# Transformer block: gated linear attention, then dense and top-2 routed expert MLPs

A Trainium2 kernel in raw Bass, and a series of changes to it. Each change is traced through the code, then its result is given.

The first phase pipelines `NT` token tiles over five engine queues: sync loads `xin` and stores rows, vector normalises, tensor multiplies, scalar applies activations, and gpsimd does powers and additions. Each compute engine's `body` handles tiles i - 1, i - 2 and i - 3, on vector and gpsimd together with tile i, with the first four and the last bodies unrolled and those between in `Fori` loops. Small buffers such as `xin`, `n_sb` and `b_sb` rotate over two or four slots, and counting semaphores release each slot. The second phase runs `step` over `TT` tiles, first dense tiles with expert 0, then routed tiles, while later experts' weights are staged in `stage_u` and `stage_d`, scaled by their absolute maximum and split into high and low fp16 halves. Gathers fetch the token rows, and accumulating scatters add each result to `out`.

## The inputs

The reference program's inputs, by name, type and shape:

~~~text
L0_attn_hidden_states: float32 [4, 1024, 256]
L0_attn_attn_norm_w: float32 [256]
L0_attn_Wq: float32 [256, 128]
L0_attn_Wk: float32 [256, 128]
L0_attn_Wv: float32 [256, 256]
L0_attn_Wg: float32 [256, 256]
L0_attn_Wgk1: float32 [256, 16]
L0_attn_Wgk2: float32 [16, 128]
L0_attn_bgk2: float32 [128]
L0_attn_gnorm_w: float32 [64]
L0_attn_Wo: float32 [256, 256]
L0_attn_mlp_norm_w: float32 [256]
L0_attn_W_gate: float32 [256, 704]
L0_attn_W_up: float32 [256, 704]
L0_attn_W_down: float32 [704, 256]
L0_ffn_norm_scale: float32 [256]
L0_ffn_w_router: float32 [8, 256]
L0_ffn_w_up: float32 [8, 1408, 256]
L0_ffn_w_down: float32 [8, 256, 704]
~~~

## The kernel

This version passes the check below. Parts that the changes do not touch are left out, as marked.

~~~python
from contextlib import ExitStack
import concourse.bass as bass
from concourse import mybir
ALU = mybir.AluOpType
ACT = mybir.ActivationFunctionType
AX = mybir.AxisListType.X
RMAX = bass.bass_isa.ReduceOp.max
F32 = mybir.dt.float32
F32R = mybir.dt.float32r
F16 = mybir.dt.float16
I32 = mybir.dt.int32
P = 128
U = 4
XS = 1024.0
WS = 8192.0
TINY = 1e-12
class Tile:
    def __init__(self, h, q):
        self.h, self.q = h, q
        self.i = h * U + q
    def back(self, k):
        d = (self.q - k) // U
        return Tile(self.h + d if d else self.h, (self.q - k) % U)
def wait(eng, sem, value):
    if isinstance(value, int) and value <= 0:
        return
    eng.wait_ge(sem, value)
def rep(ap, axis, n):
    a = ap.unsqueeze(axis)
    shape = list(a.shape)
    shape[axis] = n
    return a.to_broadcast(shape)
def program(nc, x, wqk, wvg, wgk1t, wgk2, bgk2, gnw, anw, mnw, fnw, wr, wo, wup, wdn, out):
    NTOK, D = x.shape
    NT = NTOK // P
    KD = D // P
    E = wr.shape[2]
    NH, TOPK, CH = 4, 2, 64
    DK, DV = wqk.shape[2] // 2, wvg.shape[2] // 2
    dk, dv = DK // NH, DV // NH
    QSCALE = float(dk) ** -0.5
    GSCALE = 1.0 / 16.0
    BT = 1024 // P
    R = E + 1
    NUP = wup.shape[3]
    HID = NUP // 2
    KH = (HID + P - 1) // P
    HT = HID - (KH - 1) * P
    MT = (NTOK * TOPK + E * (P - 1)) // P
    TT = NT + MT
    NSLOT = MT * P
    SL = [(0, 256), (256, 256), (512, HID - 512)]
    UPH, UPL, DNH, DNL = 0, KD * NUP, 2 * KD * NUP, 2 * KD * NUP + KH * D
    RW = DNL + KH * D
    ROW2 = NTOK + P
    assert KD == 2 and KH == 6 and NT == U * E and P == NH * dk and P == 2 * CH
    rows = nc.dram_tensor("rows", (ROW2 + NTOK, D), F32, kind="Internal").ap()
    meta = nc.dram_tensor("meta", (NSLOT, 2), I32, kind="Internal").ap()
    with ExitStack() as ctx:
        def sb(name, shape, dt=F32):
            return ctx.enter_context(nc.sbuf_tensor(name, shape, dt))
        made = {}
        def sem(name):
            if name not in made:
                made[name] = ctx.enter_context(nc.semaphore(name))
            return made[name]
        bank = [ctx.enter_context(nc.psum_tensor(f"bank{n}", [P, 512], F32)) for n in range(8)]
        ident = sb("ident", [P, P])
        ones = sb("ones", [P, P])
        tri = sb("tri", [P, P])
        fnw_sb = sb("fnw_sb", [P, KD])
        mnw_sb = sb("mnw_sb", [P, KD])
        nabs = sb("nabs", [P, 2, KD])
        nneg = sb("nneg", [P, 2, KD])
        scores = sb("scores", [P, NT, E])
        ids = sb("ids", [P, TT, 2], I32)
        tab = sb("tab", [P, TT, 3])
        etab = sb("etab", [P, TT], I32)
        ext = sb("ext", [P, 3, R])
        pairs = sb("pairs", [P, NT, TOPK, 2], I32)
        slot_i = sb("slot_i", [P, NT, TOPK], I32)
        meta_sb = sb("meta_sb", [P, MT, 2], I32)
        oneh = sb("oneh", [P, MT, E])
        iota_r = sb("iota_r", [P, E])
        ids2 = sb("ids2", [P, TT], I32)
        ptok = sb("ptok", [P, U, TOPK, 2], I32)
        pslot = sb("pslot", [P, U, TOPK], I32)
        stage_u = sb("stage_u", [P, KD, NUP])
        stage_d = sb("stage_d", [P, KH, D])
        xg = sb("xg", [P, U, D])
        idslot = sb("idslot", [P, U, 2], I32)
        tabslot = sb("tabslot", [P, U, 3])
        ysc = sb("ysc", [P, MT])
        xT_h = sb("xT_h", [P, 2, KD, P], F16)
        xT_l = sb("xT_l", [P, 2, KD, P], F16)
        sg = sb("sg", [P, HID])
        hid = sb("hid", [P, HID])
        hT_h = sb("hT_h", [P, KH, P], F16)
        hT_l = sb("hT_l", [P, KH, P], F16)
        yo = sb("yo", [P, U, D])
        pm = sb("pm", [P, KD])
        pmn = sb("pmn", [P, KD])
        pr = sb("pr", [P, 2])
        am = sb("am", [P, 2])
        amg = sb("amg", [P, 2])
# ... lines 106 to 113 left out
        def over(name, shape, dt=F32):
            n = 4
            for s in shape[1:]:
                n *= s
            t = nc.alloc_sbuf_tensor_at(name, shape, dt, offset=place[0])
            place[0] += (n + 31) // 32 * 32
            assert place[0] <= wall0 + R * RW * 2
            return t
        CQ, CK, CV, CR, CO = DK, 2 * DK, 3 * DK, 3 * DK + 2 * DV, 3 * DK + 2 * DV + E
# ... lines 123 to 210 left out
        NCST = 14 + 4 + NH + 8
        def part(r, first, n, p=P):
            return wall[0:p, bass.ds(r, 1), first:first + n].rearrange("p o n -> p (o n)")
        def up_ap(e, lo, k):
            return part(e, (UPH, UPL)[lo] + k * NUP, NUP)
        def dn_ap(e, lo):
            return part(e, (DNH, DNL)[lo], KH * D)
# ... lines 218 to 235 left out
        def phase1_done(eng):
            eng.wait_ge(sem("wo_done"), NT)
            eng.wait_ge(sem("n_ready"), NT)
            eng.wait_ge(sem("og1_ready"), NT)
            eng.wait_ge(sem("base_ready"), NT)
            for s in range(2):
                eng.wait_ge(sem(f"row_out{s}"), 16 * NT // 2)
                eng.wait_ge(sem(f"n_out{s}"), 16 * NT // 2)
                eng.wait_ge(sem(f"base_out{s}"), 16 * NT // 2)
        @block.sync
        def _(sp):
# ... lines 247 to 254 left out
            ):
                sp.dma_start(dst, src).then_inc(wsem, 16)
            sp.dma_start(stage_u[:], wup[0].rearrange("k p n -> p k n")).then_inc(sem("stage_u_in"), 16)
            sp.dma_start(stage_d[:, 0:KH - 1, :], wdn[0, 0:(KH - 1) * P, :].rearrange("(c p) n -> p c n", p=P)).then_inc(sem("stage_d_in"), 16)
            sp.dma_start(stage_d[0:HT, KH - 1, :], wdn[0, (KH - 1) * P:HID, :]).then_inc(sem("stage_d_in"), 16)
            sp.wait_ge(sem("fill_ready"), 1)
            sp.wait_ge(sem("padm"), 2)
            sp.dma_start(rows[NTOK:NTOK + P, :], zrow[:]).then_inc(sem("fill_out"), 16)
            sp.dma_start(meta.rearrange("(j p) c -> p j c", p=P), padm[:]).then_inc(sem("fill_out"), 16)
            def load(t):
                wait(sp, sem("xs_ready"), t.i - U + 1)
                wait(sp, sem("xr_ready"), t.i - U + 1)
                sp.dma_start(xin[:, t.q, :], x[bass.ds(t.i * P, P), :]).then_inc(sem(f"x_in{t.q}"), 16)
            def body(h, q, i):
                l = Tile(h, q)
                if i + 2 < NT:
                    load(l.back(-2))
                if i < NT:
                    sp.wait_ge(sem("xr_ready"), l.i + 1)
                    sp.dma_start(rows[bass.ds(l.i * P, P), :], xr[:, q % 2, :]).then_inc(sem(f"row_out{q % 2}"), 16)
                c = l.back(3)
                if 0 <= i - 3 < NT:
                    sp.wait_ge(sem("n_ready"), c.i + 1)
                    sp.dma_start(rows[bass.ds(c.i * P + ROW2, P), :], n_sb[:, c.q % 2, :]).then_inc(sem(f"n_out{c.q % 2}"), 16)
                    sp.wait_ge(sem("base_ready"), c.i + 1)
                    sp.dma_start(out[bass.ds(c.i * P, P), :], b_sb[:, c.q % 2, :]).then_inc(sem(f"base_out{c.q % 2}"), 16)
            def weights(e):
                sp.wait_ge(sem("up_lo"), 2 * e)
                sp.dma_start(stage_u[:], wup[bass.ds(e, 1), :, :, :].rearrange("o k p n -> p (o k) n")).then_inc(sem("stage_u_in"), 16)
                sp.wait_ge(sem("dn_lo"), e)
                sp.dma_start(stage_d[:, 0:KH - 1, :], wdn[bass.ds(e, 1), 0:(KH - 1) * P, :].rearrange("o (c p) n -> p (o c) n", p=P)).then_inc(sem("stage_d_in"), 16)
                sp.dma_start(stage_d[0:HT, KH - 1, :], wdn[bass.ds(e, 1), (KH - 1) * P:HID, :].rearrange("o p n -> (o p) n")).then_inc(sem("stage_d_in"), 16)
            load(Tile(0, 0))
            load(Tile(0, 1))
            for i in range(U):
                body(0, i, i)
            with sp.Fori(1, NT // U - 1) as h:
                for q in range(U):
                    body(h, q, U + q)
            weights(1)
            for i in range(NT - U, NT + 3):
                body(i // U, i % U, i)
            with sp.Fori(2, R) as e:
                weights(e)
            for q in range(U):
                sp.wait_ge(sem(f"meta_out{q}"), 16 * NT * TOPK // U)
            sp.dma_start(meta_sb[:], meta.rearrange("(j p) c -> p j c", p=P)).then_inc(sem("meta_in"), 16)
        @block.gpsimd
        def _(pool):
            g = nc.gpsimd
            g.memset(ident[:], 0.0).then_inc(sem("cst"), 1)
            g.memset(ones[:], 1.0).then_inc(sem("cst"), 1)
            g.memset(smask[:], 1.0).then_inc(sem("cst"), 1)
            g.memset(hmask[:], 0.0).then_inc(sem("cst"), 1)
            g.memset(keep[:], 1.0).then_inc(sem("cst"), 1)
# ... lines 310 to 314 left out
            g.memset(zrow[:], 0.0).then_inc(sem("fill_ready"), 1)
            g.iota(padm[:, :, 0], pattern=[[0, MT]], base=NTOK, channel_multiplier=1).then_inc(sem("padm"), 1)
            g.memset(padm[:, :, 1], 0).then_inc(sem("padm"), 1)
            pool.wait_ge(sem("padm"), 2)
            pool.wait_ge(sem("fill_ready"), 1)
            pool.wait_ge(sem("cst"), 10)
            g.memset(stage_d[HT:P, KH - 1, :], 0.0).then_inc(sem("cst"), 1)
            pool.wait_ge(sem("cst"), 11)
            g.affine_select(out=ident[:], in_=ident[:], compare_op=ALU.not_equal, fill=1.0, base=0,
# ... lines 324 to 340 left out
            g.iota(iota_r[:], pattern=[[1, E]], base=1, channel_multiplier=0, allow_small_or_imprecise_dtypes=True).then_inc(sem("cst"), 1)
            g.iota(iota_j[:], pattern=[[P, MT]], base=0, channel_multiplier=0, allow_small_or_imprecise_dtypes=True).then_inc(sem("cst"), 1)
            g.iota(ids[:, 0:NT, 0], pattern=[[P, NT]], base=ROW2, channel_multiplier=1).then_inc(sem("cst"), 1)
            g.iota(ids[:, 0:NT, 1], pattern=[[P, NT]], base=0, channel_multiplier=1).then_inc(sem("cst"), 1)
            g.memset(etab[:, 0:NT], 0).then_inc(sem("cst"), 1)
            g.iota(pairs[:, :, :, 0], pattern=[[P, NT], [0, TOPK]], base=0, channel_multiplier=1).then_inc(sem("cst"), 1)
            def allreduce(col):
                g.partition_all_reduce(am[:, col:col + 1], pr[:, col:col + 1], P, RMAX).then_inc(sem("am_up" if col == 0 else "am_dn"), 1)
            def body(h, q, i):
                l = Tile(h, q)
                a, b, c = l.back(1), l.back(2), l.back(3)
                if i < NT:
                    pool.wait_ge(sem("ve_ready"), 2 * l.i + 2)
                    wait(pool, sem("xr_ready"), l.i - 1)
                    g.tensor_tensor(sd[:, q % 2, :], ve[:], half[:, 0:2], ALU.pow).then_inc(sem("sd_ready"), 1)
                if 0 <= i - 1 < NT:
                    pool.wait_ge(sem("qe_ready"), a.i + 1)
                    wait(pool, sem("a_done"), a.i - 1)
                    g.tensor_tensor(qbd[:, a.q % 2, :, :], rep(qe[:, a.q % 2, :], 1, NH), rep(hmask[:], 2, P), ALU.mult).then_inc(sem("qbd_ready"), 1)
                if 0 <= i - 3 < NT:
                    pool.wait_ge(sem("s2e_ready"), c.i + 1)
                    wait(pool, sem("n_ready"), c.i - 1)
                    g.tensor_tensor(r2[:, c.q % 2:c.q % 2 + 1], s2e[:, c.q % 2:c.q % 2 + 1], half[:, 0:1], ALU.pow).then_inc(sem("r2_ready"), 1)
                if 0 <= i - 2 < NT:
                    pool.wait_ge(sem("rh_ready"), b.i + 1)
                    wait(pool, sem("og1_ready"), b.i)
                    g.tensor_tensor(rhp[:], rh[:], half[:], ALU.pow).then_inc(sem("rhp_ready"), 1)
                if i < NT:
                    pool.wait_ge(sem("xn_ready"), l.i + 1)
                    wait(pool, sem("base_ready"), l.i - U + 1)
                    g.tensor_tensor(xs[:, q, :], xin[:, q, :], xn[:, q, :], ALU.add).then_inc(sem("xs_ready"), 1)
                if 0 <= i - 2 < NT:
                    pool.wait_ge(sem("og1_ready"), b.i + 1)
                    wait(pool, sem("t2_done"), b.i - 1)
                    g.tensor_tensor(og[:, b.q % 2, :], og1[:], gs[:, b.q % 2, :], ALU.mult).then_inc(sem("og_ready"), 1)
                if 0 <= i - 3 < NT:
                    pool.wait_ge(sem("x2_ready"), c.i + 1)
                    wait(pool, sem(f"base_out{(c.q + 1) % 2}"), 8 * (c.i - 1 - (c.q + 1) % 2) + 16)
                    g.tensor_tensor(b_sb[:, c.q % 2, :], x2[:, c.q % 2, :], xs[:, c.q, :], ALU.add).then_inc(sem("base_ready"), 1)
            for i in range(U):
                body(0, i, i)
                if i == 1:
                    pool.wait_ge(sem("pr_up"), 1)
                    allreduce(0)
                    pool.wait_ge(sem("pr_dn"), 1)
                    allreduce(1)
            with pool.Fori(1, NT // U) as h:
                for q in range(U):
                    body(h, q, U + q)
            for i in range(NT, NT + 3):
# ... lines 391 to 394 left out
            def step(h, q, i, e=None, more=True):
                t = Tile(h, q)
                w = t.back(4)
                if i == NT:
                    pool.wait_ge(sem("tab_full"), 4)
                add = i >= 4 and i - 4 < TT
                if add:
                    pool.wait_ge(sem("y_ready"), w.i + 1)
                    wait(pool, sem("added"), w.i * 16)
                    g.tensor_copy(idslot[:, q, 1:2], ids2[:, bass.ds(w.i, 1)]).then_inc(sem("sid_ready"), 1)
                if i < TT:
                    wait(pool, sem("xt_done"), t.i - 3)
                    g.tensor_copy(idslot[:, q, 0:1], ids[:, bass.ds(t.i, 1), 0]).then_inc(sem("id_ready"), 1)
                if i < NT:
                    wait(pool, sem(f"meta_out{q}"), h * 16 * TOPK)
                    for k in range(TOPK):
                        g.tensor_copy(ptok[:, q, k, :], pairs[:, bass.ds(t.i, 1), k, :].rearrange("p o c -> p (o c)")).then_inc(sem("pt_ready"), 1)
                        g.tensor_copy(pslot[:, q, k:k + 1], slot_i[:, bass.ds(t.i, 1), k]).then_inc(sem("pt_ready"), 1)
                    pool.wait_ge(sem("pt_ready"), (t.i + 1) * 2 * TOPK)
                if add:
                    pool.wait_ge(sem("sid_ready"), w.i + 1)
                if e is not None and q < 2:
                    pool.wait_ge(sem("pr_up" if q == 0 else "pr_dn"), e + 1)
                if i < TT:
                    pool.wait_ge(sem("id_ready"), t.i + 1)
                    g.tensor_copy(tabslot[:, q, :], tab[:, bass.ds(t.i, 1), :].rearrange("p o c -> p (o c)")).then_inc(sem("tab_ready"), 1)
                    g.indirect_dma_start(out=xg[:, q, :], out_offset=None, in_=rows,
                                         in_offset=bass.IndirectOffsetOnAxis(ap=idslot[:, q, 0:1], axis=0)).then_inc(sem(f"x_gat{q}"), 16)
                if add:
                    g.indirect_dma_start(out=out, out_offset=bass.IndirectOffsetOnAxis(ap=idslot[:, q, 1:2], axis=0),
                                         in_=yo[:, q, :], in_offset=None, bounds_check=NTOK - 1, oob_is_err=False,
                                         compute_op=ALU.add).then_inc(sem("added"), 16)
                if i < NT:
                    for k in range(TOPK):
                        g.indirect_dma_start(out=meta, out_offset=bass.IndirectOffsetOnAxis(ap=pslot[:, q, k:k + 1], axis=0),
                                             in_=ptok[:, q, k, :], in_offset=None).then_inc(sem(f"meta_out{q}"), 16)
                if e is not None and q < 2:
                    allreduce(q)
            run2(pool, step)
            pool.wait_ge(sem("added"), 16 * TT)
        @block.scalar
        def _(act):
# ... lines 437 to 440 left out
            def hi_up(e, k):
                act.wait_ge(sem("fu_ready"), e + 1)
                s.activation(up_ap(e, 0, k), stage_u[:, k, :], ACT.Copy, scale=fu[:, k:k + 1]).then_inc(sem("up_hi"), 1)
            def hi_dn(e):
                act.wait_ge(sem("fd_ready"), e + 1)
                s.activation(dn_ap(e, 0), stage_d[:].rearrange("p c n -> p (c n)"), ACT.Copy, scale=fd[:]).then_inc(sem("dn_hi"), 1)
            def body(h, q, i):
                l = Tile(h, q)
                a, b, c = l.back(1), l.back(2), l.back(3)
                A, B, C = 0 <= i - 1 < NT, 0 <= i - 2 < NT, 0 <= i - 3 < NT
                ap, bp, cp = a.q % 2, b.q % 2, c.q % 2
                if A:
                    act.wait_ge(sem("t1_done"), a.i + 1)
                    wait(act, sem("vg_done"), a.i - 1)
                    s.activation(xh[:, ap].rearrange("p k n -> p (k n)"), bank[0][:, 0:D], ACT.Copy).then_inc(sem("xh_ready"), 1)
                if B:
                    act.wait_ge(sem("kt_done"), b.i + 1)
                    wait(act, sem("m_done"), b.i - 1)
                    s.activation(ken[0:CH, bp, 0, :], bank[4][0:CH, P:2 * P], ACT.Copy).then_inc(sem("ken_ready"), 1)
                    s.activation(ken[CH:P, bp, 1, :], bank[4][CH:P, P:2 * P], ACT.Copy).then_inc(sem("ken_ready"), 1)
                if C:
                    act.wait_ge(sem("t2_done"), c.i + 1)
                    wait(act, sem("wo_done"), c.i)
                    s.activation(oh_[:].rearrange("p k n -> p (k n)"), bank[6][:, 0:D], ACT.Copy).then_inc(sem("oh_ready"), 1)
                if A:
                    act.wait_ge(sem("qk_done"), a.i + 1)
                    s.activation(au[:], bank[1][:, 0:P], ACT.Abs, bias=bgk[:]).then_inc(sem("au_ready"), 1)
                    act.wait_ge(sem("au_ready"), a.i + 1)
                    s.activation(e1[:], au[:], ACT.Exp, scale=-1.0).then_inc(sem("e1_ready"), 1)
                    act.wait_ge(sem("e1_ready"), a.i + 1)
                    wait(act, sem("gl_ready"), a.i)
                    s.activation(le[:], e1[:], ACT.Ln, bias=ones[:, 0:1]).then_inc(sem("le_ready"), 1)
                    act.wait_ge(sem("vg_done"), a.i + 1)
                    wait(act, sem("m_done"), a.i - 1)
                    wait(act, sem("o_done"), a.i - 1)
                    s.activation(v_sb[:, ap, :], bank[2][:, 0:DV], ACT.Copy).then_inc(sem("v_ready"), 1)
                    wait(act, sem("gs1_ready"), a.i)
                    s.activation(eg[:], bank[2][:, DV:2 * DV], ACT.Exp, scale=-1.0).then_inc(sem("eg_ready"), 1)
                if C:
                    act.wait_ge(sem("x2_ready"), c.i + 1)
                    s.activation(sq2[:], x2[:, cp, :], ACT.Square, accum_out=s2[:, cp:cp + 1]).then_inc(sem("s2_ready"), 1)
                if A:
                    act.wait_ge(sem("bs_ready"), a.i + 1)
                    wait(act, sem("st_steps"), 5 * (a.i - 1))
                    s.activation(eb[:, ap, :], bs[:], ACT.Exp, scale=GSCALE).then_inc(sem("eb_ready"), 1)
                    wait(act, sem("ke_ready"), a.i)
                    s.activation(enb[:], bs[:], ACT.Exp, scale=-GSCALE).then_inc(sem("enb_ready"), 1)
                if C:
                    act.wait_ge(sem("r2_ready"), c.i + 1)
                    wait(act, sem(f"n_out{1 - cp}"), 8 * (c.i - 1 - (1 - cp)) + 16)
                    s.activation(n_sb[:, cp, :], x2[:, cp, :], ACT.Copy, scale=r2[:, cp:cp + 1]).then_inc(sem("n_ready"), 1)
                if B:
                    act.wait_ge(sem("o_done"), b.i + 1)
                    wait(act, sem("ss_ready"), b.i)
                    s.activation(sq[:], bank[5][:, 0:DV], ACT.Square).then_inc(sem("sq_ready"), 1)
            for i in range(U):
                body(0, i, i)
                if i == 1:
                    hi_up(0, 0)
                    hi_up(0, 1)
                if i == 2:
                    hi_dn(0)
            with act.Fori(1, NT // U) as h:
                for q in range(U):
                    body(h, q, U + q)
# ... lines 506 to 512 left out
            def step(h, q, i, e=None, more=True):
                t = Tile(h, q)
                u, d = t.back(1), t.back(2)
                if 0 <= i - 2 < TT:
                    act.wait_ge(sem("ht_done"), d.i + 1)
                    wait(act, sem("dn_done"), d.i)
                    s.activation(hT_h[:, 0:4, :].rearrange("p c n -> p (c n)"), bank[5][:], ACT.Copy).then_inc(sem("hth_ready"), 1)
                    s.activation(hT_h[:, 4, :], bank[6][:, 0:P], ACT.Copy).then_inc(sem("hth_ready"), 1)
                    s.activation(hT_h[0:HT, 5, :], bank[6][0:HT, P:2 * P], ACT.Copy).then_inc(sem("hth_ready"), 1)
                if i < TT:
                    act.wait_ge(sem("xt_done"), t.i + 1)
                    wait(act, sem("up_done"), 3 * (t.i - 1))
                    s.activation(xT_h[:, q % 2].rearrange("p k n -> p (k n)"), bank[0][:, 0:D], ACT.Copy, scale=XS).then_inc(sem("xth_ready"), 1)
                if 0 <= i - 1 < TT:
                    act.wait_ge(sem("tab_ready"), u.i + 1)
                    for n, (o, w) in enumerate(SL):
                        act.wait_ge(sem("up_done"), 3 * u.i + n + 1)
                        wait(act, sem("h_ready"), 3 * (u.i - 1) + n + 1)
                        s.activation(sg[:, o:o + w], bank[1 + n][:, 0:w], ACT.Silu, scale=tabslot[:, u.q, 0:1]).then_inc(sem("sg_ready"), 1)
                if e is not None:
                    if q < 2:
                        hi_up(e, q)
                    if q == 2:
                        hi_dn(e)
            run2(act, step)
        @block.vector
        def _(dve):
# ... lines 540 to 555 left out
            dve.wait_ge(sem("cst"), NCST)
            def amax_up(e, n):
                dve.wait_ge(sem("stage_u_in"), (e + 1) * 16)
                v.tensor_reduce(pm[:], stage_u[:], AX, ALU.max, apply_absolute_value=True).then_inc(sem("pm_steps"), 1)
                dve.wait_ge(sem("pm_steps"), 2 * e + 1)
                v.tensor_tensor(pmn[:], pm[:], nabs[:, n, :], ALU.mult).then_inc(sem("pm_steps"), 1)
                dve.wait_ge(sem("pm_steps"), 2 * e + 2)
                v.tensor_reduce(pr[:, 0:1], pmn[:], AX, ALU.max).then_inc(sem("pr_up"), 1)
            def amax_dn(e):
                dve.wait_ge(sem("stage_d_in"), (e + 1) * 32)
                v.tensor_reduce(pr[:, 1:2], stage_d[:].rearrange("p c n -> p (c n)"), AX, ALU.max, apply_absolute_value=True).then_inc(sem("pr_dn"), 1)
            def scale_up(e, nw):
                n = sem("su_steps")
                dve.wait_ge(sem("am_up"), e + 1)
                v.tensor_scalar(amg[:, 0:1], am[:, 0:1], TINY, None, ALU.max).then_inc(n, 1)
                dve.wait_ge(n, 3 * e + 1)
                v.reciprocal(ia[:, 0:1], amg[:, 0:1]).then_inc(n, 1)
                v.tensor_scalar(ext[:, 0, bass.ds(e, 1)], amg[:, 0:1], 1.0 / (WS * XS), None, ALU.mult).then_inc(n, 1)
                dve.wait_ge(n, 3 * e + 3)
                v.tensor_scalar(fu[:], nw[:], ia[:, 0:1], WS, ALU.mult, ALU.mult).then_inc(sem("fu_ready"), 1)
                v.tensor_scalar(ext[:, 1, bass.ds(e, 1)], ia[:, 0:1], 0.5 / (WS * XS), None, ALU.mult).then_inc(sem("kap_ready"), 1)
            def scale_dn(e):
                n = sem("sd_steps")
                dve.wait_ge(sem("am_dn"), e + 1)
                v.tensor_scalar(amg[:, 1:2], am[:, 1:2], TINY, None, ALU.max).then_inc(n, 1)
                dve.wait_ge(n, 4 * e + 1)
                v.reciprocal(ia[:, 1:2], amg[:, 1:2]).then_inc(n, 1)
                v.tensor_tensor(am2[:], amg[:, 0:1], amg[:, 0:1], ALU.mult).then_inc(n, 1)
                dve.wait_ge(n, 4 * e + 3)
                v.tensor_scalar(fd[:], ia[:, 1:2], WS, None, ALU.mult).then_inc(sem("fd_ready"), 1)
                v.tensor_scalar(ext[:, 2, bass.ds(e, 1)], am2[:], amg[:, 1:2], 2.0 / WS, ALU.mult, ALU.mult).then_inc(n, 1)
            def lo_up(e, k):
                dve.wait_ge(sem("up_hi"), 2 * e + k + 1)
                v.scalar_tensor_tensor(up_ap(e, 1, k), stage_u[:, k, :], fu[:, k:k + 1], up_ap(e, 0, k), ALU.mult, ALU.subtract).then_inc(sem("up_lo"), 1)
            def lo_dn(e):
                dve.wait_ge(sem("dn_hi"), e + 1)
                v.scalar_tensor_tensor(dn_ap(e, 1), stage_d[:].rearrange("p c n -> p (c n)"), fd[:], dn_ap(e, 0), ALU.mult, ALU.subtract).then_inc(sem("dn_lo"), 1)
            def low_rows(a):
                ap = a.q % 2
                dve.wait_ge(sem("xh_ready"), a.i + 1)
                v.tensor_tensor(xl[:, ap].rearrange("p k n -> p (k n)"), bank[0][:, 0:D],
                                xh[:, ap].rearrange("p k n -> p (k n)").bitcast(F32), ALU.subtract).then_inc(sem("xl_ready"), 1)
            def body(h, q, i):
                l = Tile(h, q)
                a, b, c = l.back(1), l.back(2), l.back(3)
                A, B, C = 0 <= i - 1 < NT, 0 <= i - 2 < NT, 0 <= i - 3 < NT
                ap, bp, cp = a.q % 2, b.q % 2, c.q % 2
                if i < NT:
                    n = sem("ln_steps")
                    dve.wait_ge(sem(f"x_in{q}"), 16 * h + 16)
                    v.bn_stats(st[:], xin[:, q, :]).then_inc(n, 1)
                    dve.wait_ge(n, 2 * l.i + 1)
                    if A:
# ... lines 609 to 624 left out
                if A:
                    dve.wait_ge(sem("qk_done"), a.i + 1)
                    dve.wait_ge(sem("au_ready"), a.i + 1)
                    v.tensor_scalar(mu[:], bank[1][:, 0:P], bgk[:], 0.0, ALU.add, ALU.min).then_inc(sem("mu_ready"), 1)
                    v.tensor_copy(scores[:, bass.ds(a.i, 1), :].rearrange("p o e -> p (o e)"), bank[1][:, 3 * P:3 * P + E]).then_inc(sem("sc_ready"), 1)
                if B:
                    n = sem("st_steps")
# ... lines 632 to 640 left out
                    v.scalar_tensor_tensor(tst[:], tst[:], eb[:, bp, CH - 1:CH], bank[4][:, dv:2 * dv], ALU.mult, ALU.add).then_inc(n, 1)
                    v.tensor_tensor(fac[:], eb[:, bp, P - 1:P], keep[:, bass.ds(b.i + 1, 1)], ALU.mult).then_inc(n, 1)
                if A:
                    dve.wait_ge(sem("le_ready"), a.i + 1)
# ... lines 645 to 649 left out
                if C:
                    dve.wait_ge(sem("wo_done"), c.i + 1)
                    wait(dve, sem("n_ready"), c.i - 1)
                    wait(dve, sem("base_ready"), c.i - 1)
                    v.tensor_tensor(x2[:, cp, :], bank[7][:, 0:D], xn[:, c.q, :], ALU.add).then_inc(sem("x2_ready"), 1)
                if A:
                    dve.wait_ge(sem("eg_ready"), a.i + 1)
# ... lines 657 to 669 left out
                if C:
                    dve.wait_ge(sem("s2_ready"), c.i + 1)
                    wait(dve, sem("r2_ready"), c.i - 1)
                    v.tensor_scalar(s2e[:, cp:cp + 1], s2[:, cp:cp + 1], 1.0 / D, 1e-6, ALU.mult, ALU.add).then_inc(sem("s2e_ready"), 1)
                if B:
                    dve.wait_ge(sem("sq_ready"), b.i + 1)
                    v.tensor_reduce(ss[:], sq[:].rearrange("p (h e) -> p h e", h=NH), AX, ALU.add).then_inc(sem("ss_ready"), 1)
                    dve.wait_ge(sem("ss_ready"), b.i + 1)
                    wait(dve, sem("rhp_ready"), b.i)
                    v.tensor_scalar(rh[:], ss[:], 1.0 / dv, 1e-6, ALU.mult, ALU.add).then_inc(sem("rh_ready"), 1)
                if i < NT:
                    dve.wait_ge(sem("sd_ready"), l.i + 1)
                    wait(dve, sem("x2_ready"), l.i - U + 1)
                    wait(dve, sem("xs_ready"), l.i - U + 1)
                    v.tensor_scalar(xn[:, q, :], xin[:, q, :], mv[:, q % 2, 0:1], sd[:, q % 2, 0:1], ALU.subtract, ALU.mult).then_inc(sem("xn_ready"), 1)
                    wait(dve, sem("t1_done"), l.i - 1)
                    wait(dve, sem(f"row_out{q % 2}"), 8 * (l.i - q % 2))
                    v.tensor_scalar(xr[:, q % 2, :], xin[:, q, :], mv[:, q % 2, 0:1], sd[:, q % 2, 1:2], ALU.subtract, ALU.mult).then_inc(sem("xr_ready"), 1)
                if B:
                    dve.wait_ge(sem("rhp_ready"), b.i + 1)
# ... lines 690 to 692 left out
            for i in range(U):
                body(0, i, i)
                if i == 0:
                    amax_up(0, 0)
                    amax_dn(0)
                if i == 1:
                    scale_up(0, mnw_sb)
                    scale_dn(0)
                if i == 2:
                    lo_up(0, 0)
                    lo_up(0, 1)
                if i == 3:
                    lo_dn(0)
            with dve.Fori(1, NT // U) as h:
                for q in range(U):
                    body(h, q, U + q)
            for i in range(NT, NT + 3):
                body(i // U, i % U, i)
            rs = [0]
            def link(ins):
                rs[0] += 1
                ins.then_inc(sem("rt_steps"), 1)
                dve.wait_ge(sem("rt_steps"), rs[0])
            flat = lambda t: t[:].rearrange("p t e -> p (t e)")
            dve.wait_ge(sem("sc_ready"), NT)
            def pick(src, m, oh):
                link(v.tensor_reduce(m[:], src[:], AX, ALU.max))
                link(v.tensor_tensor(eqm[:], src[:], rep(m[:], 2, E), ALU.is_equal))
                link(v.scalar_tensor_tensor(key[:], eqm[:], float(-E), rep(iota_e8[:], 1, NT), ALU.mult, ALU.add))
                link(v.tensor_reduce(ix[:], key[:], AX, ALU.min))
                link(v.tensor_tensor(oh[:], rep(ix[:], 2, E), rep(iota_e[:], 1, NT), ALU.is_equal))
            pick(scores, m1, oh1)
# ... lines 725 to 742 left out
            for k, o in enumerate((oh1, oh2)):
                link(v.tensor_tensor(eqm[:], key[:], o[:], ALU.mult))
                link(v.tensor_reduce(slf[:, :, k], eqm[:], AX, ALU.add))
            v.tensor_copy(slot_i[:], slf[:]).then_inc(sem("slots_ready"), 1)
            dve.wait_ge(sem("ex_ready"), 2)
            link(v.tensor_reduce(den[:], ex[:], AX, ALU.add))
            link(v.reciprocal(rden[:], den[:]))
            v.tensor_copy(pairs[:, :, 0, 1].bitcast(F32), rden[:]).then_inc(sem("pair_ready"), 1)
            dve.wait_ge(sem("pair_ready"), 1)
            v.tensor_tensor(pairs[:, :, 1, 1].bitcast(F32), em2[:], rden[:], ALU.mult).then_inc(sem("slots_ready"), 1)
            link(v.tensor_tensor(cmp[:], rep(iota_j[:], 2, E), rep(end[:], 1, MT), ALU.is_ge))
            link(v.tensor_reduce(rj[:], cmp[:], AX, ALU.add))
            link(v.tensor_scalar(rj[:], rj[:], float(E - 1), 1.0, ALU.min, ALU.add))
            v.tensor_copy(etab[:, NT:TT], rj[:]).then_inc(sem("etab_ready"), 1)
            link(v.tensor_tensor(oneh[:], rep(rj[:], 2, E), rep(iota_r[:], 1, MT), ALU.is_equal))
            dve.wait_ge(sem("kap_ready"), 1)
            dve.wait_ge(sem("sd_steps"), 4)
            for n in range(3):
                v.tensor_scalar(tab[:, 0:NT, n], ones[:, 0:NT], ext[:, n, 0:1], None, ALU.mult).then_inc(sem("tab_dense"), 1)
            link(v.tensor_copy(ids2[:, 0:NT], ids[:, 0:NT, 1]))
            amax_up(1, 1)
            phase1_done(dve)
            def step(h, q, i, e=None, more=True):
                t = Tile(h, q)
                u, d, y = t.back(1), t.back(2), t.back(3)
                if i == NT:
                    dve.wait_ge(sem("meta_in"), 16)
                    dve.wait_ge(sem("up_lo"), 2 * R)
                    dve.wait_ge(sem("kap_ready"), R)
                    dve.wait_ge(sem("sd_steps"), 4 * R)
                    prod = stage_u[:, 0, 0:MT * E].rearrange("p (j e) -> p j e", e=E)
                    for n in range(3):
                        link(v.tensor_tensor(prod, oneh[:], rep(ext[:, n, 1:R], 1, MT), ALU.mult))
                        if n < 2:
                            v.tensor_reduce(tab[:, NT:TT, n], prod, AX, ALU.add).then_inc(sem("tab_full"), 1)
                            dve.wait_ge(sem("tab_full"), n + 1)
                        else:
                            link(v.tensor_reduce(ysc[:], prod, AX, ALU.add))
                            v.tensor_tensor(tab[:, NT:TT, 2], ysc[:], meta_sb[:, :, 1].bitcast(F32), ALU.mult).then_inc(sem("tab_full"), 1)
                    v.tensor_copy(ids[:, NT:TT, 0], meta_sb[:, :, 0]).then_inc(sem("tab_full"), 1)
                    link(v.tensor_copy(ids2[:, NT:TT], meta_sb[:, :, 0]))
                if 0 <= i - 2 < TT:
                    for n, (c0, c1, rr_, b_) in enumerate(((0, 4, P, 5), (4, 5, P, 6), (5, 6, HT, 6))):
                        dve.wait_ge(sem("hth_ready"), 3 * d.i + 3)
                        f = 0 if b_ == 5 else (c0 - 4) * P
                        v.tensor_tensor(hT_l[0:rr_, c0:c1, :].rearrange("p c n -> p (c n)"), bank[b_][0:rr_, f:f + (c1 - c0) * P],
                                        hT_h[0:rr_, c0:c1, :].rearrange("p c n -> p (c n)"), ALU.subtract).then_inc(sem("htl_ready"), 1)
                if 0 <= i - 3 < TT:
                    dve.wait_ge(sem("dn_done"), y.i + 1)
                    wait(dve, sem("added"), 16 * (y.i - 1))
                    v.tensor_scalar(yo[:, y.q, :], bank[7][:, 0:D], tabslot[:, y.q, 2:3], None, ALU.mult).then_inc(sem("y_ready"), 1)
                if i < TT:
                    dve.wait_ge(sem("xth_ready"), t.i + 1)
                    v.scalar_tensor_tensor(xT_l[:, q % 2].rearrange("p k n -> p (k n)"), bank[0][:, 0:D], XS,
                                           xT_h[:, q % 2].rearrange("p k n -> p (k n)"), ALU.mult, ALU.subtract).then_inc(sem("xtl_ready"), 1)
                if e is not None:
                    if q == 0:
                        scale_up(e, fnw_sb)
                    if q == 1:
                        scale_dn(e)
                        lo_up(e, 0)
                    if q == 2:
                        lo_up(e, 1)
                    if q == 3:
                        lo_dn(e)
                if 0 <= i - 1 < TT:
                    for n, (o, w) in enumerate(SL):
                        dve.wait_ge(sem("sg_ready"), 3 * u.i + n + 1)
                        wait(dve, sem("ht_done"), u.i)
                        v.scalar_tensor_tensor(hid[:, o:o + w], bank[1 + n][:, w:2 * w], tabslot[:, u.q, 1:2], sg[:, o:o + w],
                                               ALU.mult, ALU.mult).then_inc(sem("h_ready"), 1)
                if e is not None:
                    if q == 0:
                        amax_dn(e)
                    if q == 3 and more:
                        amax_up(e + 1, 1)
            run2(dve, step)
        @block.tensor
        def _(pe):
            m = nc.tensor
            def three(outp, hi, lo, whi, wlo, first, last):
                m.matmul(outp, hi, whi, start=first, stop=False, skip_group_check=True)
                m.matmul(outp, hi, wlo, start=False, stop=False, skip_group_check=True)
                return m.matmul(outp, lo, whi, start=False, stop=last, skip_group_check=True)
# ... lines 827 to 831 left out
            def body(h, q, i):
                l = Tile(h, q)
                a, b, c = l.back(1), l.back(2), l.back(3)
                A, B, C = 0 <= i - 1 < NT, 0 <= i - 2 < NT, 0 <= i - 3 < NT
# ... lines 836 to 906 left out
            m.matmul(bank[4][:, 256:512], ones[:], ohs[:].rearrange("p t e -> p (t e)"), start=True, stop=True).then_inc(sem("px_done"), 1)
            pe.wait_ge(sem("up_lo"), 2)
            pe.wait_ge(sem("dn_lo"), 1)
            def step(h, q, i, e=None, more=True):
                t = Tile(h, q)
                u, d = t.back(1), t.back(2)
                if 0 <= i - 2 < TT:
                    pe.wait_ge(sem("h_ready"), 3 * d.i + 3)
                    wait(pe, sem("htl_ready"), 3 * d.i)
                    for c in range(KH):
                        w = P if c < KH - 1 else HT
                        ins = m.transpose(bank[5 + c // 4][0:w, (c % 4) * P:(c % 4 + 1) * P], hid[:, c * P:c * P + w], ident[:])
                    ins.then_inc(sem("ht_done"), 1)
                if i < TT:
                    pe.wait_ge(sem(f"x_gat{q}"), 16 * h + 16)
                    wait(pe, sem("xtl_ready"), t.i)
                    for k in range(KD):
                        ins = m.transpose(bank[0][:, k * P:(k + 1) * P], xg[:, q, k * P:(k + 1) * P], ident[:])
                    ins.then_inc(sem("xt_done"), 1)
                if i == NT + 1:
                    pe.wait_ge(sem("up_lo"), 2 * R)
                    pe.wait_ge(sem("dn_lo"), R)
                    pe.wait_ge(sem("etab_ready"), 1)
                if 0 <= i - 1 < TT:
                    r = pe.value_load(etab[0:1, bass.ds(u.i, 1)], min_val=0, max_val=R - 1)
                    pe.wait_ge(sem("xtl_ready"), u.i + 1)
                    for n, (o, w) in enumerate(SL):
                        wait(pe, sem("h_ready"), 3 * (u.i - 1) + n + 1)
                        for k in range(KD):
                            xhi, xlo = xT_h[:, u.q % 2, k, :], xT_l[:, u.q % 2, k, :]
                            ins = three(bank[1 + n][:, 0:2 * w], xhi, xlo, part(r, UPH + k * NUP + 2 * o, 2 * w), part(r, UPL + k * NUP + 2 * o, 2 * w),
                                        k == 0, k == KD - 1)
                        ins.then_inc(sem("up_done"), 1)
                if 0 <= i - 2 < TT:
                    r = pe.value_load(etab[0:1, bass.ds(d.i, 1)], min_val=0, max_val=R - 1)
                    pe.wait_ge(sem("htl_ready"), 3 * d.i + 3)
                    wait(pe, sem("y_ready"), d.i)
                    for c in range(KH):
                        w = P if c < KH - 1 else HT
                        ins = three(bank[7][:, 0:D], hT_h[0:w, c, :], hT_l[0:w, c, :], part(r, DNH + c * D, D, w), part(r, DNL + c * D, D, w),
                                    c == 0, c == KH - 1)
                    ins.then_inc(sem("dn_done"), 1)
            run2(pe, step)
def kernel(**inputs):
# ... lines 951 to 955 left out
    B, T, D = x.shape
    chunks = lambda w: np.ascontiguousarray(w.reshape(D // P, P, w.shape[-1]))
    column = lambda w: np.ascontiguousarray(w.reshape(-1, P).T)
    H = a["attn_W_gate"].shape[1]
# ... lines 960 to 979 left out
    args = [nc.dram_tensor(f"in_{k}", v.shape, mybir.dt.from_np(v.dtype), kind="ExternalInput").ap() for k, v in arrays.items()]
    args.append(nc.dram_tensor("out_x", (B * T, D), F32, kind="ExternalOutput").ap())
# ... lines 982 to 985 left out
~~~

## The check

Each version is built for the chip and then run in the instruction-level simulator with its race detector on. The run must end, and the outputs must be finite and agree with the reference within bounds. A version can fail by a data race (a PSUM bank conflict among them), a semaphore race, a deadlock, NaN or inf, wrong values, a read of memory that it has not written, or a refusal by the build. The simulator fills memory that was never written with NaN and refuses most reads of bytes that still belong to an earlier tile.

## Change 1, to the kernel above

~~~diff
--- before.py
+++ after.py
@@ -74,7 +74,7 @@
         nneg = sb("nneg", [P, 2, KD])
         scores = sb("scores", [P, NT, E])
         ids = sb("ids", [P, TT, 2], I32)
-        tab = sb("tab", [P, TT, 3])
+        tab = sb("tab", [P, TT, 4])
         etab = sb("etab", [P, TT], I32)
         ext = sb("ext", [P, 3, R])
         pairs = sb("pairs", [P, NT, TOPK, 2], I32)
@@ -89,8 +89,7 @@
         stage_d = sb("stage_d", [P, KH, D])
         xg = sb("xg", [P, U, D])
         idslot = sb("idslot", [P, U, 2], I32)
-        tabslot = sb("tabslot", [P, U, 3])
-        ysc = sb("ysc", [P, MT])
+        tabslot = sb("tabslot", [P, U, 4])
         xT_h = sb("xT_h", [P, 2, KD, P], F16)
         xT_l = sb("xT_l", [P, 2, KD, P], F16)
         sg = sb("sg", [P, HID])
@@ -278,12 +277,6 @@
                     sp.dma_start(rows[bass.ds(c.i * P + ROW2, P), :], n_sb[:, c.q % 2, :]).then_inc(sem(f"n_out{c.q % 2}"), 16)
                     sp.wait_ge(sem("base_ready"), c.i + 1)
                     sp.dma_start(out[bass.ds(c.i * P, P), :], b_sb[:, c.q % 2, :]).then_inc(sem(f"base_out{c.q % 2}"), 16)
-            def weights(e):
-                sp.wait_ge(sem("up_lo"), 2 * e)
-                sp.dma_start(stage_u[:], wup[bass.ds(e, 1), :, :, :].rearrange("o k p n -> p (o k) n")).then_inc(sem("stage_u_in"), 16)
-                sp.wait_ge(sem("dn_lo"), e)
-                sp.dma_start(stage_d[:, 0:KH - 1, :], wdn[bass.ds(e, 1), 0:(KH - 1) * P, :].rearrange("o (c p) n -> p (o c) n", p=P)).then_inc(sem("stage_d_in"), 16)
-                sp.dma_start(stage_d[0:HT, KH - 1, :], wdn[bass.ds(e, 1), (KH - 1) * P:HID, :].rearrange("o p n -> (o p) n")).then_inc(sem("stage_d_in"), 16)
             load(Tile(0, 0))
             load(Tile(0, 1))
             for i in range(U):
@@ -291,10 +284,15 @@
             with sp.Fori(1, NT // U - 1) as h:
                 for q in range(U):
                     body(h, q, U + q)
-            weights(1)
             for i in range(NT - U, NT + 3):
                 body(i // U, i % U, i)
-            with sp.Fori(2, R) as e:
+            def weights(e):
+                sp.wait_ge(sem("up_lo"), 2 * e)
+                sp.dma_start(stage_u[:], wup[bass.ds(e, 1), :, :, :].rearrange("o k p n -> p (o k) n")).then_inc(sem("stage_u_in"), 16)
+                sp.wait_ge(sem("dn_lo"), e)
+                sp.dma_start(stage_d[:, 0:KH - 1, :], wdn[bass.ds(e, 1), 0:(KH - 1) * P, :].rearrange("o (c p) n -> p (o c) n", p=P)).then_inc(sem("stage_d_in"), 16)
+                sp.dma_start(stage_d[0:HT, KH - 1, :], wdn[bass.ds(e, 1), (KH - 1) * P:HID, :].rearrange("o p n -> (o p) n")).then_inc(sem("stage_d_in"), 16)
+            with sp.Fori(1, R) as e:
                 weights(e)
             for q in range(U):
                 sp.wait_ge(sem(f"meta_out{q}"), 16 * NT * TOPK // U)
@@ -375,7 +373,7 @@
                     g.tensor_tensor(og[:, b.q % 2, :], og1[:], gs[:, b.q % 2, :], ALU.mult).then_inc(sem("og_ready"), 1)
                 if 0 <= i - 3 < NT:
                     pool.wait_ge(sem("x2_ready"), c.i + 1)
-                    wait(pool, sem(f"base_out{(c.q + 1) % 2}"), 8 * (c.i - 1 - (c.q + 1) % 2) + 16)
+                    wait(pool, sem(f"base_out{c.q % 2}"), 8 * (c.i - c.q % 2))
                     g.tensor_tensor(b_sb[:, c.q % 2, :], x2[:, c.q % 2, :], xs[:, c.q, :], ALU.add).then_inc(sem("base_ready"), 1)
             for i in range(U):
                 body(0, i, i)
@@ -487,7 +485,7 @@
                     s.activation(enb[:], bs[:], ACT.Exp, scale=-GSCALE).then_inc(sem("enb_ready"), 1)
                 if C:
                     act.wait_ge(sem("r2_ready"), c.i + 1)
-                    wait(act, sem(f"n_out{1 - cp}"), 8 * (c.i - 1 - (1 - cp)) + 16)
+                    wait(act, sem(f"n_out{cp}"), 8 * (c.i - cp))
                     s.activation(n_sb[:, cp, :], x2[:, cp, :], ACT.Copy, scale=r2[:, cp:cp + 1]).then_inc(sem("n_ready"), 1)
                 if B:
                     act.wait_ge(sem("o_done"), b.i + 1)
@@ -703,6 +701,7 @@
                     lo_up(0, 1)
                 if i == 3:
                     lo_dn(0)
+                    amax_up(1, 1)
             with dve.Fori(1, NT // U) as h:
                 for q in range(U):
                     body(h, q, U + q)
@@ -760,7 +759,6 @@
             for n in range(3):
                 v.tensor_scalar(tab[:, 0:NT, n], ones[:, 0:NT], ext[:, n, 0:1], None, ALU.mult).then_inc(sem("tab_dense"), 1)
             link(v.tensor_copy(ids2[:, 0:NT], ids[:, 0:NT, 1]))
-            amax_up(1, 1)
             phase1_done(dve)
             def step(h, q, i, e=None, more=True):
                 t = Tile(h, q)
@@ -777,8 +775,8 @@
                             v.tensor_reduce(tab[:, NT:TT, n], prod, AX, ALU.add).then_inc(sem("tab_full"), 1)
                             dve.wait_ge(sem("tab_full"), n + 1)
                         else:
-                            link(v.tensor_reduce(ysc[:], prod, AX, ALU.add))
-                            v.tensor_tensor(tab[:, NT:TT, 2], ysc[:], meta_sb[:, :, 1].bitcast(F32), ALU.mult).then_inc(sem("tab_full"), 1)
+                            link(v.tensor_reduce(tab[:, NT:TT, 3], prod, AX, ALU.add))
+                            v.tensor_tensor(tab[:, NT:TT, 2], tab[:, NT:TT, 3], meta_sb[:, :, 1].bitcast(F32), ALU.mult).then_inc(sem("tab_full"), 1)
                     v.tensor_copy(ids[:, NT:TT, 0], meta_sb[:, :, 0]).then_inc(sem("tab_full"), 1)
                     link(v.tensor_copy(ids2[:, NT:TT], meta_sb[:, :, 0]))
                 if 0 <= i - 2 < TT:
~~~

The change gives `tab` and `tabslot` a fourth column in place of `ysc`, moves `weights(1)` after the sync tail and `amax_up(1, 1)` into the vector prologue, and re-indexes the `base_out` and `n_out` waits. Two things are to be checked: whether `amax_up(1, 1)` can get its `stage_u_in` count without later vector work, and whether every `tab` element copied into `tabslot` has been written.

`amax_up(1, 1)` opens with `dve.wait_ge(sem("stage_u_in"), (e + 1) * 16)`, a threshold of 32. Expert 0's load supplies 16. The other 16 come from `weights(1)`, which sync now issues behind all its phase-one bodies. In the body of tile 4 sync stops at `sp.wait_ge(sem("xr_ready"), l.i + 1)`, a count of 5. Vector adds one to `xr_ready` per body, so bodies 0 to 3 bring it to 4. `amax_up(1, 1)` stands at `i == 3`, ahead of vector's loop. Vector holds at 16 of 32 and sync at 4 of 5, each needing an instruction queued behind the other's wait: a deadlock.

`tabslot` is a second fault. The `tab_dense` loop, `for n in range(3)`, fills columns 0 to 2 of rows `0:NT`, and the reduction into column 3 covers `NT:TT`. The `tabslot` copy reads four columns, so a dense tile takes an element outside both writes. That copy is in `step`, behind gpsimd's phase-one bodies, whose body 4 already needs `xn_ready` from the halted vector queue.

Verdict: it deadlocks.

Result: the version deadlocked.

~~~text
DeadlockException: Deadlock detected!
simulate(): machine quiescent with 10 timeline(s) still parked — deadlock:
  Core 0: SP waits for DVE, DVE waits for SP.
  The program has branches, so an instruction said to be still to come may never run.
  Core 0: SP is stuck at I-9905 (FusedRegOps, just before kernel.py:273): xr_ready (Sem107) is 4 and must be >= 5. DVE I-2737 (TensorScalarPtr, kernel.py:685) would add 1, but comes 58 instructions after I-2611, where DVE is stuck; 3 more instructions would add to it.
  Core 0: DVE is stuck at I-2611 (TensorReduce, kernel.py:557): stage_u_in (Sem101) is 16 and must be >= 32. SP I-390 (DMACopy, kernel.py:291) would add 16, but comes 64 instructions after I-9905, where SP is stuck.
[cut]
~~~

## Change 2, to the kernel above

~~~diff
--- before.py
+++ after.py
@@ -375,7 +375,7 @@
                     g.tensor_tensor(og[:, b.q % 2, :], og1[:], gs[:, b.q % 2, :], ALU.mult).then_inc(sem("og_ready"), 1)
                 if 0 <= i - 3 < NT:
                     pool.wait_ge(sem("x2_ready"), c.i + 1)
-                    wait(pool, sem(f"base_out{(c.q + 1) % 2}"), 8 * (c.i - 1 - (c.q + 1) % 2) + 16)
+                    wait(pool, sem(f"base_out{c.q % 2}"), 8 * (c.i - c.q % 2))
                     g.tensor_tensor(b_sb[:, c.q % 2, :], x2[:, c.q % 2, :], xs[:, c.q, :], ALU.add).then_inc(sem("base_ready"), 1)
             for i in range(U):
                 body(0, i, i)
~~~

The change makes the gpsimd wait before writing `b_sb` use the `base_out` semaphore of the tile's own parity instead of the other parity, with a matching count. Two things are to be checked: whether the new count covers the store that last read the `b_sb` slot being overwritten, and whether each `base_out` semaphore has at most one store outstanding, so that its count identifies a finished store.

With `U` = 4, slot `c.q % 2` is the parity p of `c.i`. Slot p was last read by sync's `out` store for tile c.i - 2, and each such store adds 16 to `base_out{p}`. The stores of that parity before tile c.i number (c.i - p) / 2, worth 8 * (c.i - p), exactly the threshold. Tile 4 asks 32, for tiles 0 and 2; tile 5 asks 32, for tiles 1 and 3. Tiles 0 and 1 ask 0, their slots being unused. The addition into `b_sb` therefore follows the whole increment of the store that read its slot.

Sync's store for tile c.i waits for `base_ready` at c.i + 1, an increment attached to the addition behind this wait, so it cannot add to the count early. The addition for tile c.i - 2 waited for every store of that parity through c.i - 4, so one store per semaphore is outstanding. The Trainium skill's DMA page says only the full 16 marks landed data, and here no younger store can fill it. The awaited store needs `base_ready` only at c.i - 1, already supplied.

Verdict: it passes the check.

Result: the version passed the check.

## Change 3, to the kernel above

~~~diff
--- before.py
+++ after.py
@@ -291,10 +291,15 @@
             with sp.Fori(1, NT // U - 1) as h:
                 for q in range(U):
                     body(h, q, U + q)
-            weights(1)
             for i in range(NT - U, NT + 3):
                 body(i // U, i % U, i)
-            with sp.Fori(2, R) as e:
+            def weights(e):
+                sp.wait_ge(sem("up_lo"), 2 * e)
+                sp.dma_start(stage_u[:], wup[bass.ds(e, 1), :, :, :].rearrange("o k p n -> p (o k) n")).then_inc(sem("stage_u_in"), 16)
+                sp.wait_ge(sem("dn_lo"), e)
+                sp.dma_start(stage_d[:, 0:KH - 1, :], wdn[bass.ds(e, 1), 0:(KH - 1) * P, :].rearrange("o (c p) n -> p (o c) n", p=P)).then_inc(sem("stage_d_in"), 16)
+                sp.dma_start(stage_d[0:HT, KH - 1, :], wdn[bass.ds(e, 1), (KH - 1) * P:HID, :].rearrange("o p n -> (o p) n")).then_inc(sem("stage_d_in"), 16)
+            with sp.Fori(1, R) as e:
                 weights(e)
             for q in range(U):
                 sp.wait_ge(sem(f"meta_out{q}"), 16 * NT * TOPK // U)
~~~

The change redefines `weights` after the sync engine's phase-one tail and issues expert 1's load there, in a loop that now starts at 1. Two things are to be checked: whether the tail can finish without anything that waits for expert 1's `stage_u_in` or `stage_d_in`, and whether the `up_lo` and `dn_lo` waits in `weights` protect the staging buffers for every `e` in the loop.

Sync's tail bodies wait for `xs_ready`, `xr_ready`, `n_ready` and `base_ready`, none above `NT`. Vector's `amax_up(1, 1)`, which wants `stage_u_in` at 32, stands after its last phase-one body, and `amax_dn(1)`, which wants `stage_d_in` at 64, is in `step`. Scalar's `hi_up` for expert 1 and gpsimd's `pr_up` wait for it are in `step` too. The tail's counts are thus reached with expert 0's load alone. `weights(1)` then passes on `up_lo` 2 and `dn_lo` 1, which vector's prologue supplies.

`stage_u` is read for expert e - 1 by `amax_up`, `hi_up` and `lo_up`. The reduction leads through `pr_up`, `am_up` and `fu_ready` to `hi_up`; `lo_up` waits for `up_hi` and adds to `up_lo`, two per expert. A count of `2 * e` therefore lies behind every reader. For `stage_d` the chain is `pr_dn`, `am_dn`, `fd_ready`, `dn_hi`, `dn_lo`, one per expert, and the wait is for `e`. Both hold for `e` from 1 to R - 1.

Verdict: it passes the check.

Result: the version passed the check.

## Change 4, on top of change 2

~~~diff
--- before.py
+++ after.py
@@ -487,7 +487,7 @@
                     s.activation(enb[:], bs[:], ACT.Exp, scale=-GSCALE).then_inc(sem("enb_ready"), 1)
                 if C:
                     act.wait_ge(sem("r2_ready"), c.i + 1)
-                    wait(act, sem(f"n_out{1 - cp}"), 8 * (c.i - 1 - (1 - cp)) + 16)
+                    wait(act, sem(f"n_out{cp}"), 8 * (c.i - cp))
                     s.activation(n_sb[:, cp, :], x2[:, cp, :], ACT.Copy, scale=r2[:, cp:cp + 1]).then_inc(sem("n_ready"), 1)
                 if B:
                     act.wait_ge(sem("o_done"), b.i + 1)
~~~

The change makes the scalar engine's wait before writing `n_sb` use the `n_out` semaphore of the tile's own parity, with a matching count. Two things are to be checked: whether the count `8 * (c.i - cp)` covers the store that last read the `n_sb` slot being overwritten, and whether each `n_out` semaphore has at most one store outstanding when that count is read.

Scalar writes `n_sb[:, cp, :]` for tile c.i, where `cp` is the parity of c.i because `U` is 4. The earlier reader of that slot is sync's store into `rows` for tile c.i - 2, which adds 16 to `n_out{cp}`. Tile 2 asks 8 * 2 = 16, the store of tile 0. Tile 7 asks 8 * (7 - 1) = 48, the stores of tiles 1, 3 and 5. Tiles 0 and 1 ask 0. The threshold equals the whole sum of the older stores of that parity, so the copy starts after the slot's reader has landed.

Tile 7's own store waits for `n_ready` at 8, and the eighth increment is attached to the copy behind this wait. Tile 5's copy had waited for 32, so tile 3's store was finished before tile 5's was issued. One store per `n_out` semaphore is outstanding when the count is read, and the full-16 rule of the Trainium skill's DMA page applies to it alone. Sync issues tile 5's store on `n_ready` 6, which the copies through tile 5 have already given.

Verdict: it passes the check.

Result: the version passed the check.

## Change 5, on top of change 3

~~~diff
--- before.py
+++ after.py
@@ -380,7 +380,7 @@
                     g.tensor_tensor(og[:, b.q % 2, :], og1[:], gs[:, b.q % 2, :], ALU.mult).then_inc(sem("og_ready"), 1)
                 if 0 <= i - 3 < NT:
                     pool.wait_ge(sem("x2_ready"), c.i + 1)
-                    wait(pool, sem(f"base_out{(c.q + 1) % 2}"), 8 * (c.i - 1 - (c.q + 1) % 2) + 16)
+                    wait(pool, sem(f"base_out{c.q % 2}"), 8 * (c.i - c.q % 2))
                     g.tensor_tensor(b_sb[:, c.q % 2, :], x2[:, c.q % 2, :], xs[:, c.q, :], ALU.add).then_inc(sem("base_ready"), 1)
             for i in range(U):
                 body(0, i, i)
@@ -492,7 +492,7 @@
                     s.activation(enb[:], bs[:], ACT.Exp, scale=-GSCALE).then_inc(sem("enb_ready"), 1)
                 if C:
                     act.wait_ge(sem("r2_ready"), c.i + 1)
-                    wait(act, sem(f"n_out{1 - cp}"), 8 * (c.i - 1 - (1 - cp)) + 16)
+                    wait(act, sem(f"n_out{cp}"), 8 * (c.i - cp))
                     s.activation(n_sb[:, cp, :], x2[:, cp, :], ACT.Copy, scale=r2[:, cp:cp + 1]).then_inc(sem("n_ready"), 1)
                 if B:
                     act.wait_ge(sem("o_done"), b.i + 1)
~~~

The change makes the waits before writing `b_sb` and `n_sb` use the `base_out` and `n_out` semaphores of the tile's own parity, with matching counts. Two things are to be checked: whether each new count covers the store that last read the slot being overwritten, and whether no two stores sharing one `base_out` or `n_out` semaphore can be in flight together.

The parity of `c.q` is that of `c.i`, since `U` is 4; call it p. Slot p of `b_sb` and of `n_sb` was last read by sync's stores for tile c.i - 2, which add 16 to `base_out{p}` and `n_out{p}`. Tile 6 asks each semaphore for 8 * 6 = 48, the stores of tiles 0, 2 and 4. Tile 7 asks 8 * (7 - 1) = 48, those of tiles 1, 3 and 5. In general 8 * (c.i - p) is 16 for each of the (c.i - p) / 2 older stores, so gpsimd's addition and scalar's copy both follow the slot's last reader.

Sync issues tile 6's stores on `base_ready` and `n_ready` at 7, increments attached to the instructions behind these two waits. Tile 4's writes waited for 32, so tile 2's stores had landed before tile 4's were issued. Each semaphore thus has one store in flight, and no younger store can fill its count. Tile 4's stores need the counts at 5, given two tiles earlier, so neither wait depends on itself.

Verdict: it passes the check.

Result: the version passed the check.

## Change 6, on top of change 4

~~~diff
--- before.py
+++ after.py
@@ -375,7 +375,7 @@
                     g.tensor_tensor(og[:, b.q % 2, :], og1[:], gs[:, b.q % 2, :], ALU.mult).then_inc(sem("og_ready"), 1)
                 if 0 <= i - 3 < NT:
                     pool.wait_ge(sem("x2_ready"), c.i + 1)
-                    wait(pool, sem(f"base_out{c.q % 2}"), 8 * (c.i - c.q % 2))
+                    wait(pool, sem(f"base_out{(c.q + 1) % 2}"), 8 * (c.i - 1 - (c.q + 1) % 2) + 16)
                     g.tensor_tensor(b_sb[:, c.q % 2, :], x2[:, c.q % 2, :], xs[:, c.q, :], ALU.add).then_inc(sem("base_ready"), 1)
             for i in range(U):
                 body(0, i, i)
~~~

The change returns the gpsimd wait before `b_sb` to the `base_out` semaphore of the other parity, counting the preceding tile's store, and leaves the `n_out` wait on its own parity. Two things are to be checked: whether this wait, with the one made a tile earlier, orders the `b_sb` write after the slot's last store, and whether the sync engine can complete the preceding store without this tile's `base_ready`.

For tile 4 the wait names `base_out1` and asks 8 * (4 - 1 - 1) + 16 = 32, the stores of tiles 1 and 3. For tile 5 it names `base_out0` and asks 8 * (5 - 1 - 0) + 16 = 48, those of tiles 0, 2 and 4. Tile 0's value is 0 and is dropped. Each later tile waits for the whole store of its predecessor, the youngest store that sync can have issued by then. Tile 5 reuses slot 1 of `b_sb`, last read by tile 3's store, and gpsimd had already waited for that store before tile 4's addition. The write is ordered after the slot's reader.

Sync issues tile 4's `out` store in its body 7, behind `xs_ready` 6, `xr_ready` 8, `n_ready` 5 and `base_ready` 5. Gpsimd waits for it in body 8, with the `xs` and `sd` of tile 7, the `r2` of tile 4 and the addition of tile 4 already issued. Scalar's copy for tile 4 asks `n_out0` for 32, the stores of tiles 0 and 2. None of these needs `base_ready` at 6, tile 5's increment, so no circle forms.

Verdict: it passes the check.

Result: the version passed the check.
